# A change to a kernel

A Trainium2 kernel in raw Bass. Each change is traced through the code before it is run; then its result is given, and at the end why.

## The inputs

From the reference program:

~~~python
kernel_name = 'mk_decoder_postln_d1_seqx_r8_faa8b7'
~~~

The reference program's inputs, by name, type and shape:

~~~text
x: float32 [8, 256, 128]
ctx_1024: float32 [8, 256, 128]
L0_attn_ln_w: float32 [128]
L0_attn_ln_b: float32 [128]
L0_attn_W_in: float32 [128, 580]
L0_attn_dt_bias: float32 [4]
L0_attn_A_log: float32 [4]
L0_attn_D: float32 [4]
L0_attn_rms_w: float32 [256]
L0_attn_W_out: float32 [256, 128]
L0_xattn_Wq: float32 [128, 128]
L0_xattn_bq: float32 [128]
L0_xattn_Wk: float32 [128, 128]
L0_xattn_bk: float32 [128]
L0_xattn_Wv: float32 [128, 128]
L0_xattn_bv: float32 [128]
L0_xattn_Wo: float32 [128, 128]
L0_xattn_bo: float32 [128]
L0_ffn_gate_kernel: float32 [128, 8]
L0_ffn_w0: float32 [8, 128, 512]
L0_ffn_w1: float32 [8, 128, 512]
L0_ffn_wo: float32 [8, 512, 128]
~~~

## The kernel

This version passes the check below. Parts that the changes do not touch are left out, as marked.

~~~python
from contextlib import ExitStack
import itertools
import numpy as np
import concourse.bass as bass
from concourse import mybir
F32 = mybir.dt.float32
F32R = mybir.dt.float32r
I32 = mybir.dt.int32
U32 = mybir.dt.uint32
BF16 = mybir.dt.bfloat16
ACT = mybir.ActivationFunctionType
ALU = mybir.AluOpType
AX_X = mybir.AxisListType.X
P = 128
B = 8
S = 256
D = 128
NT = B * S // P
TPS = S // P
DI = 256
NS = 32
NH = 4
HP = DI // NH
ROPE = NS // 2
DZ = 2 * DI + 2 * NS
DIN = DZ + NH
AH = 16
HD = D // AH
GJ = 4
GR = AH // GJ
RING = 4
# ... lines 32 to 38 stand in the diff
BANK = 512
TOPK = 2
T = B * S
SLOT_TILES = TOPK * T // P + NE - 1
LT = T // P
PAIRS = T * TOPK
FULL_BATCHES = (5, 7)
FULL_TILES = [-(-(b * S * TOPK - NE * (P - 1)) // P) for b in FULL_BATCHES]
LAST_PART = len(FULL_BATCHES)
PART_BATCHES = (*FULL_BATCHES, B)
TILE_GROUPS = [slice(t, u) for t, u in zip([0, *FULL_TILES], [*FULL_TILES, SLOT_TILES])]
ROW, ROW_CODE, ROW_WEIGHT = D + 2, D, D + 1
EXPERT_ROWS = T + P
SLOT_ROWS = P + NE * EXPERT_ROWS
W_HEAD, W_REST, W_OUT, W_ALL = 0, 2 * FF, 4 * FF, 6 * FF
W_RING = NT * D // FF
PIECES = 3 * NE
XG, AHEAD = 8, 4
# ... lines 57 to 63 stand in the diff
END_TILES, END_BY_ACT = (0, 2, 6, 10, 14, 16), 12
END_LAST = len(END_TILES) - 2
LAGS = (('load_queries', 12), ('query', 11), ('turn_x1', 10), ('mix_norm', 9), ('mix_residual', 7), ('mix_project', 7), ('turn_mixed', 6))
# ... lines 67 to 74 stand in the diff
    return [slice(e - w, e) for e, w in zip(ends, widths)], ends[-1]
(IDENT, W_IN, LN_W, LN_B, DT_BIAS), N_FIRST = columns(P, DIN, 1, 1, NH)
(W_K, W_V, B_Q, B_K, B_V), N_KV = columns(D, D, 1, 1, D)
(ROPE_CS, W_O_MIX, A_LOG), N_MIX = columns(2 * TPS * 2 * ROPE, 2 * D, NH)
(CAUSAL, BELOW, ABOVE, EXPERT_OFFSET, W_Q, W_O, B_O, D_SKIP, RMS_W, GATE, MASK, CODES, SPARE, IOTA, ROW_BASE, FULL_BASE), N_REST = columns(
    P, P, P, 1, D, D, D, NH, 2, NE, NE, B * TOPK * TPS, SLOT_TILES, SLOT_TILES, 1, 1)
Y_RING = 6
class Queue:
    def __init__(self, engine):
        self.engine, self.reached = engine, {}
    def wait_ge(self, sem, value):
        if self.reached.get(id(sem), 0) < value:
            self.engine.wait_ge(sem, value)
            self.reached[id(sem)] = value
# ... lines 89 to 96 left out
class Bank:
    def __init__(self, queue):
        self.queue, self.sem, self.value = queue, None, 0
    def freed_at(self, sem, value):
        self.sem, self.value = sem, value
# ... lines 102 to 104 left out
def tile_step(t):
    return FIRST_PACE * min(t, FIRST_TILES) + PACE * max(t - FIRST_TILES, 0) - LEADS_IN
def mixer_step(n):
    for stage, lag in LAGS:
        for b in range(B):
            if n == tile_step(TPS * b + TPS - 1) + lag:
                yield stage, b
                if stage == "query":
                    yield "load_keys", b
    for stage, lag in TILE_LAGS:
        for t in range(NT):
            if n == tile_step(t) + lag:
                yield stage, t
def after_attention(n):
    for (stage, lag), sooner in zip(AFTER, SOONER):
        for b in range(B):
            if n == PAIRS_B * (b + 1) + 1 + (sooner if b >= SOON_FROM else lag):
                yield from stage(b)
def whole(name):
    return lambda b: ((name, b),)
def half(name, part):
    return lambda b: ((name, b, part),)
# ... lines 127 to 142 left out
COUNTED = PAIRS_B * FULL_BATCHES[0] + 1 + 15
END_HALVES = {
    0: (("silu_table",), ("weigh", NPAIR // 2 - 1, 0), ("split_x2", B - 2)),
    1: (("weigh", NPAIR // 2 - 1, 1), ("evacuate", B - 1, 1)),
# ... lines 147 to 166 left out
LAST_MIXER = tile_step(NT - 1) + LAGS[0][1]
def front_order():
    yield "norm_inputs", 0
    for i in range(NT + 1):
# ... lines 171 to 176 left out
        elif i >= 2:
# ... lines 178 to 204 left out
def tiles_step(n):
    for stage, lag in (("count_tiles", 1), ("rank_tiles", 2), ("place_tiles", 3)):
        if n == COUNTED + lag:
            yield stage, 0
    if n == NPAIR - 4:
        for i in range(AHEAD):
            yield "load_tile", i
    if n == NPAIR - 2:
        for i in range(TURNED_AHEAD):
            yield "turn_x2", i
        yield "expert_of", 0
def middle_order():
    piece = 0
    for n in range(FIRST_STEP, NPAIR):
        quad, odd = divmod(n, 2)
        exps = n if 0 <= n < NPAIR else None
        maxima = n + LEAD if 0 <= n + LEAD < NPAIR else None
        if exps is not None or maxima is not None:
            yield "scores", exps, maxima
        if exps is not None:
            yield "exps", exps
# ... lines 226 to 234 stand in the diff
            yield "weigh", weighed, odd
            if odd and weighed % GR == GR // 2 - 1:
                yield "evacuate", weighed // GR, 0
        yield from (stage for stage in after_attention(n) if stage[0] not in READY)
        yield from mixer_step(n)
# ... lines 240 to 249 stand in the diff
            yield "unread_step", n
        elif n % PAIRS_B == GR - 1:
            yield "unread_step", n
        if n in UNREAD_IN_MIX:
            yield "unread_in_mix", UNREAD_IN_MIX[n]
    for h, half_tile in enumerate(expert_halves()):
        yield from END_HALVES.get(h, ())
        if 0 <= h - CLEAR_FROM < NE:
            yield "clear_rows", h - CLEAR_FROM
        yield from half_tile
HALF_SET, ZO_SET, E_SET, ZEROS_SET, VALS_ONES, ROUTE_CONSTS, W_OUT_SET = 1, 3, 4, 5, 6, 10, 12
ONE_SET, SP_IN, DT_READY, A_READY, AV_ZERO = 1, 2, 3, 4, 5
SP_EXP, SP_LN, NEG_A_EXP, CS_SET, DEC_SET = 1, 2, 3, 4, 7
SUMS_MM, CS_T = 1, 2
USED, SELECTED, ADDRESSED = 6, 7, 8
RANKED, ADDRESSES = 5, 6
SIGNALS = (
    "consts_g steps_pe steps_v steps_a own_v "
    "var own_g rstd xn xn_t hT proj_mm proj dts rot ctx_t cT kv_mm split_hi split_lo valsb "
    "bc_t bcT score_mm score diff fall xdt skip xdec decay mat state_mm state off_mm "
    "y_mm y_sum y_gated sq yT_t yT rms_in rms out_mm r1 ln1_var ln1_in ln1 x1 x1_t x1T "
    "q_mm max_mm nmax nm_split nm_t nm_out exp_mm probs av_mm av_lo av_hi heads_t o_norm o_t oT wo_mm "
    "r2 ln2_var ln2_in ln2 x2 x2_t x2T rows_x2 gate_mm logit ge topped chosen rank_mm counted w_hi w_lo "
    "xg_t xT_hi xT_lo up_mm sil hid turn_mm hsT_hi hsT_lo down_mm y_half y_add y_x2 y_last "
    "end_var end_in end_scaled end_ln out_act out_dve"
# ... lines 275 to 281 stand in the diff
    ctx = ExitStack()
    with ctx:
        def sb(name, shape, dt=F32):
            return ctx.enter_context(nc.sbuf_tensor(name, shape, dt))
        psum = ctx.enter_context(nc.psum_tensor("banks", [P, 8, BANK], F32))
        def bank(n, k=1):
            return psum[:, n, :] if k == 1 else psum[:, n:n + k, :].rearrange("p k n -> p (k n)")
        s = {name: ctx.enter_context(nc.semaphore(f"s_{name}")) for name in SIGNALS}
        a = {name: ctx.enter_context(nc.semaphore(f"a_{name}")) for name in ARRIVALS}
        TE, V, C, G = nc.tensor, nc.vector, nc.scalar, nc.gpsimd
        EXPS, MAXIMA, AV, MISC, Y_SUMS, MIX = bank(0, 2), bank(2, 2), bank(4), bank(5), bank(6), bank(7)
        first, kv, rest = sb("first", [P, N_FIRST]), sb("kv", [P, N_KV]), sb("rest", [P, N_REST])
        ident, w_in, dt_bias = first[:, IDENT], first[:, W_IN], first[:, DT_BIAS]
        wk, wv, bv = kv[:, W_K], kv[:, W_V], kv[:, B_V]
        causal, after, before = rest[:, CAUSAL], rest[:, BELOW], rest[:, ABOVE]
# ... lines 297 to 300 left out
        stats = sb("stats", [P, NT, 6])
        mv = sb("mv", [P, NT, 2])
        rstd = sb("rstd", [P, NT])
        minus_half = sb("minus_half", [P, NT // 2])
        rs_u = sb("rs_u", [P, NT])
        end_mean = sb("end_mean", [P, NT])
        one = sb("one", [P, 1])
        scores_in = sb("scores_in", [P, 2 * RING, GR, S], F32R)
        keys, queries = scores_in[:, 0:RING], scores_in[:, RING:2 * RING]
        probs_all = sb("probs_all", [P, 4, 2, TPS, S])
        vals = sb("vals", [P, NT, AH, HD + 1])
        cT = sb("cT", [P, 2, S])
        x1 = sb("x1", [P, NT, D])
# ... lines 314 to 321 stand in the diff
        mv2 = sb("mv2", [P, TPS, 2])
        rs2 = sb("rs2", [P, TPS])
        logit = sb("logit", [P, TPS, NE])
        top = sb("top", [P, TPS, 8])
        topi = sb("topi", [P, TPS, 8], U32)
        choice = sb("choice", [P, TOPK, TPS, NE])
        chosen = sb("chosen", [P, TPS, NE], BF16)
        before_b = sb("before_b", [P, P], BF16)
        ones_b = sb("ones_b", [P, P], BF16)
        count = sb("count", [P, NE])
        picked = sb("picked", [P, TOPK, TPS, NE])
        rows = sb("rows", [P, 2, TOPK, TPS, ROW])
        zeros = sb("zeros", [P, ROW])
# ... lines 335 to 411 left out
        hs_at = RING * GR * S
# ... lines 413 to 418 left out
        def probs(n):
            return probs_all[:, n % 4]
        def in_group(t):
            return slice(32 * (t % GROUP), 32 * (t % GROUP) + NS), t // GROUP
        def tiles(ap):
            return ap.rearrange("b (t p) d -> p (b t) d", p=P)
        def y_rows(k):
            return y_dram[Y_RING * P + k * T:Y_RING * P + (k + 1) * T].rearrange("(p t) d -> p t d", t=NT)
        def end_groups():
            for g in range(END_LAST + 1):
                yield g, slice(END_TILES[g], END_TILES[g + 1])
        W_FIRST, W_KV, W_REST_N = 16, 16, 16 * 2
        INIT = 16 * 3
# ... lines 432 to 437 stand in the diff
            return bank(6, 2) if second_slot(n) else MAXIMA
        def up_bank(i, j):
            return bank(2 * ((i + 1) % 2) + j)
        def hidden_bank(i):
            return bank(4) if i < TURNED_ALONE else bank(4 + i % 2)
        def tile_sums(part):
            sums = bank(2) if part == 0 else MISC
            at = sums[0:1, P:P + 2 * P].rearrange("p (i c) -> p i c", i=2)[:, :, 0:len(range(SLOT_TILES)[TILE_GROUPS[part]])]
            return sums[:, 0:1], at
        def tile_counts(part):
            if part:
                return count[:, :], used_s[:, :]
            return bank(2)[:, 2 * NE:3 * NE], bank(2)[:, NE:NE + 1]
# ... lines 451 to 460 left out
        def sync_program():
            q, SY = Queue(nc.sync), nc.sync
            def load_tiles(dst, name, t0, n, sem):
                SY.dma_start(dst[:, t0:t0 + n, :], tiles(A[name])[:, t0:t0 + n, :]).then_inc(sem, 16)
# ... lines 465 to 467 left out
            SY.dma_start(mix_params[:, :], A["mix"]).then_inc(a["w_rest"], 16)
# ... lines 469 to 471 left out
            SY.dma_start(rest[:, :], A["rest"]).then_inc(a["w_rest"], 16)
            q.wait_ge(s["consts_g"], ZO_SET)
            for i, dram in enumerate((q_dram, k_dram)):
                SY.dma_start(dram.rearrange("b p c q -> p c b q")[:, 3],
                             zo[:, i, :].unsqueeze(1).to_broadcast([P, B, S])).then_inc(a["init_dram"], 16)
            q.wait_ge(s["consts_g"], ZEROS_SET)
            SY.dma_start(slots_dram[0:P, :], zeros[:, :]).then_inc(a["init_dram"], 16)
            def keys_values(b):
# ... lines 480 to 482 left out
                SY.dma_start(k_dram[b, :, 0:3:2, :], head.unsqueeze(1).to_broadcast([P, 2, S])).then_inc(a[f"kw{slot}"], 16)
                q.wait_ge(s["split_lo"], b + 1)
                SY.dma_start(k_dram[b, :, 1, :], rest).then_inc(a[f"kw{slot}"], 16)
            def query(b):
# ... lines 487 to 490 left out
                SY.dma_start(q_dram[b, :, 0:2, :], head.unsqueeze(1).to_broadcast([P, 2, S])).then_inc(a[f"qw{slot}"], 16)
                SY.dma_start(q_dram[b, :, 2, :], rest).then_inc(a[f"qw{slot}"], 16)
            def load_keys(b):
                r = b % RING
                q.wait_ge(a[f"kw{b % 2}"], 32 * (b // 2 + 1))
                q.wait_ge(a["init_dram"], INIT)
                q.wait_ge(s["exp_mm"], PAIRS_B * (b - RING + 1))
                for j in range(GJ):
                    src = k_dram[b, 32 * j:32 * j + 32].rearrange("(r d) c q -> (d c) r q", r=GR)
                    SY.dma_start(keys[32 * j:32 * j + 32, r, :, :].bitcast(F32), src).then_inc(a[f"kr{r}"], 16)
            def load_queries(b):
                r = b % RING
                q.wait_ge(a[f"qw{b % 2}"], 32 * (b // 2 + 1))
                q.wait_ge(a["init_dram"], INIT)
                q.wait_ge(s["exp_mm"], PAIRS_B * (b - RING + 1))
# ... lines 506 to 516 stand in the diff
            def load_sums(t):
                if t < TURNED_SUMS:
                    return
                q.wait_ge(a["cs_out"], 16)
                q.wait_ge(s["decay"], t - 3)
                src = cs_dram[NH * t:NH * (t + 1)].rearrange("(o h) l -> o (h l)", o=1).to_broadcast([P, NH * P])
                SY.dma_start(cs_wide[:, t % 4].rearrange("p h l -> p (h l)"), src).then_inc(a[f"cs{t % 4}"], 16)
            def clear_rows(e):
                q.wait_ge(s["steps_v"], 3 * LAST_PART + USED)
                at = SY.value_load(clear_at[0:1, e:e + 1], min_val=0, max_val=SLOT_ROWS - P)
                SY.dma_start(slots_dram[bass.ds(at, P), :], zeros[:, :]).then_inc(a["init_dram"], 16)
            def load_tile(i):
                q.wait_ge(s["steps_v"], tile_ready(i))
                for r in range(2):
# ... lines 531 to 533 left out
                q.wait_ge(s["exp_mm"], PAIRS_B * (FULL_BATCHES[0] + 1))
                q.wait_ge(s["y_x2"], i - XG + 1)
                at = SY.value_load(tile_at[0:1, 1, i:i + 1], min_val=0, max_val=SLOT_ROWS - P)
                SY.dma_start(xg[:, i % XG, :], slots_dram[bass.ds(at, P), :]).then_inc(a[f"g{i % XG}"], 16)
            def load_weights(n):
                e, i = divmod(n, 3)
                r = n % W_RING
# ... lines 541 to 544 left out
                q.wait_ge(s["w_lo"], n - W_RING + 1)
                if i < 2:
                    SY.dma_start(w_raw[:, r, :], A[f"L0_ffn_w{i}"][e]).then_inc(a[f"e{r}"], 16)
                else:
                    SY.dma_start(w_raw[:, r, :].rearrange("p (c d) -> p c d", c=FC),
                                 A["L0_ffn_wo"][e].rearrange("(c p) d -> p c d", p=P)).then_inc(a[f"e{r}"], 16)
            stages = dict(keys_values=keys_values, query=query, load_keys=load_keys, load_queries=load_queries,
                          maxima_out=maxima_out, load_weights=load_weights, sums=sums, load_sums=load_sums,
                          clear_rows=clear_rows, load_tile=load_tile)
            for order in (front_order, middle_order):
                for stage, *at in order():
                    if stage in stages:
                        stages[stage](*at)
            all_scattered(q)
            for g, tt in end_groups():
                SY.dma_start(y_back[0][:, tt, :], y_rows(0)[:, tt, :]).then_inc(end_rows(g), 16)
            for g, tt in end_groups():
                q.wait_ge(s["out_act"], min(tt.stop, END_BY_ACT))
                q.wait_ge(s["out_dve"], tt.stop - END_BY_ACT)
                SY.dma_start(tiles(out)[:, tt, :], x2[:, tt, :]).then_inc(a["out_done"], 16)
            q.wait_ge(a["out_done"], 16 * (END_LAST + 1))
        def tensor_program():
            q = Queue(nc.tensor)
            misc, mix_bank = Bank(q), Bank(q)
            misc.freed_at(s["fall"], TURNED_SUMS)
# ... lines 570 to 628 left out
            def unread_step(n):
# ... lines 630 to 634 left out
                if n in (ALL_MAXIMA - 1, ALL_MAXIMA):
                    q.wait_ge(s["nmax"], NPAIR - 1)
                    TE.matmul(MIX[:, 0:S], ident, kv[:, 0:S], start=True, stop=True)
                    return
                if n > ALL_MAXIMA:
                    q.wait_ge(s["nmax"], NPAIR)
# ... lines 641 to 643 left out
                for _ in range(1 + (n > 4 and n % PAIRS_B < GR)):
# ... lines 645 to 655 left out
            def mix_matrix(t):
                b, k = divmod(t, TPS)
                if k == 0:
# ... lines 659 to 664 left out
                    mix_bank.freed_at(s["state"], b + 1)
            def mix(t):
                b, k = divmod(t, TPS)
# ... lines 668 to 682 left out
            def turn_mixed(b):
# ... lines 684 to 691 left out
                mix_bank.freed_at(s["yT"], b + 1)
            def mix_project(b):
# ... lines 694 to 700 left out
                mix_bank.freed_at(s["r1"], TPS * (b + 1))
            def turn_x1(b):
# ... lines 703 to 707 left out
                mix_bank.freed_at(s["x1T"], b + 1)
            def query(b):
# ... lines 710 to 712 left out
                mix_bank.freed_at(s["split_lo"], B + b + 1)
            def maximum(n, k, i):
                b, pr = divmod(n, PAIRS_B)
                ring, (r, half) = b % RING, divmod(pr, 2)
                j = 2 * half + i
                rows_j = slice(32 * j, 32 * j + 32)
                return TE.matmul(maxima_of(n)[:, i * BANK + k * S:i * BANK + (k + 1) * S],
                                 queries[rows_j, ring, r, k * P:(k + 1) * P], keys[rows_j, ring, r, :],
                                 start=True, stop=True, tile_position=(32 * j, 0))
            def exponent(n, k, i):
                b, pr = divmod(n, PAIRS_B)
                ring, (r, half) = b % RING, divmod(pr, 2)
                j = 2 * half + i
                rows_j = slice(32 * j, 32 * j + 32)
                return TE.matmul(EXPS[:, i * BANK + k * S:i * BANK + (k + 1) * S],
                                 keys[rows_j, ring, r, k * P:(k + 1) * P], queries[rows_j, ring, r, :],
                                 start=True, stop=True, tile_position=(32 * j, 0))
            def scores(n, later):
                if later is not None:
                    b = later // PAIRS_B
                    q.wait_ge(a[f"qr{b % RING}"], 64 * (b // RING + 1))
                    q.wait_ge(a[f"kr{b % RING}"], 64 * (b // RING + 1))
                    slots = 2 if later - LEAD > LAST_MIXER else 1
                    q.wait_ge(s["nmax"], later - slots + 1)
                    if second_slot(later):
                        q.wait_ge(s["y_sum"], NT)
# ... lines 739 to 746 stand in the diff
                        last = k == TPS - 1 and i == 1
                        if n is not None:
                            m = exponent(n, k, i)
                            if last:
                                m.then_inc(s["exp_mm"], 1)
                        if later is not None:
# ... lines 753 to 766 stand in the diff
                    q.wait_ge(s["probs"], 2 * quad + 2)
                    q.wait_ge(s["steps_v"], AV_ZERO)
                    q.wait_ge(s["av_lo"], (quad // 2 + 1) // 2)
                    q.wait_ge(s["av_hi"], quad // 2 // 2)
                for j in range(GJ):
                    m = TE.matmul(AV[32 * j:32 * j + HD + 1, r % 2 * S:(r % 2 + 1) * S],
                                  vals[:, TPS * b + k, GR * j + r, :], probs(2 * quad + j // 2)[:, j % 2, k, :],
                                  start=k == 0, stop=k == 1, tile_position=(0, 32 * j))
                if k == 1:
                    m.then_inc(s["av_mm"], 1)
            def divide(b, half):
                q.wait_ge(s["av_lo"], b + 1)
                q.wait_ge(s["av_hi"], b + 1)
                misc.wait()
                for g in range(4):
                    m = TE.transpose(MISC[:, g * P:(g + 1) * P], avT[:, g * S + half * P:g * S + (half + 1) * P], ident)
                m.then_inc(s["heads_t"], 1)
                misc.freed_at(s["o_norm"], TPS * b + half + 1)
            def turn_heads(b):
                q.wait_ge(s["o_norm"], TPS * b + 2)
                misc.wait()
                for k in range(TPS):
                    m = TE.transpose(MISC[:, k * P:(k + 1) * P], o_sb[:, k, :], ident)
                m.then_inc(s["o_t"], 1)
                misc.freed_at(s["oT"], b + 1)
            def out_project(b):
                misc.wait()
                q.wait_ge(a["w_rest"], W_REST_N)
                for k in range(TPS):
                    TE.matmul(MISC[:, k * P:(k + 1) * P], causal[0:1, :], bo[0:1, :], start=True, stop=False)
                    if k == 0:
                        q.wait_ge(s["oT"], b + 1)
                    m = TE.matmul(MISC[:, k * P:(k + 1) * P], oT[:, k * P:(k + 1) * P], wo[:, :], start=False, stop=True)
                m.then_inc(s["wo_mm"], 1)
                misc.freed_at(s["r2"], b + 1)
            def split_x2(b):
                misc.wait()
# ... lines 804 to 806 left out
                for k in range(TPS):
                    m = TE.transpose(MISC[:, k * P:(k + 1) * P], x2[:, TPS * b + k, :], ident)
                m.then_inc(s["x2_t"], 1)
                misc.freed_at(s["x2T"], b + 1)
            def gate_top(b):
                misc.wait()
                q.wait_ge(s["x2T"], b + 1)
                for k in range(TPS):
                    for rows in COLUMN_HALVES:
                        m = TE.matmul(MISC[rows, k * NE:(k + 1) * NE], x2T[:, k * P + rows.start:k * P + rows.stop], gate[:, :],
                                      start=True, stop=True, tile_position=(0, rows.start))
                m.then_inc(s["gate_mm"], 1)
                misc.freed_at(s["logit"], b + 1)
            def rank_chosen(b):
                q.wait_ge(s["chosen"], b + 1)
                q.wait_ge(s["consts_g"], ROUTE_CONSTS)
                misc.wait()
                for t in range(TPS):
                    for u in range(t):
                        TE.matmul(MISC[:, t * NE:(t + 1) * NE], ones_b[:, :], chosen[:, u, :], start=u == 0, stop=False)
                    TE.matmul(MISC[:, t * NE:(t + 1) * NE], before_b[:, :], chosen[:, t, :], start=t == 0, stop=True)
                for t in range(TPS):
                    m = TE.matmul(MISC[:, TPS * NE:(TPS + 1) * NE], ones_b[:, :], chosen[:, t, :],
                                  start=t == 0, stop=t == TPS - 1)
                m.then_inc(s["rank_mm"], 1)
                misc.freed_at(s["counted"], b + 1)
            def rank_tiles(part):
                q.wait_ge(s["steps_v"], 3 * part + USED)
                q.wait_ge(s["consts_g"], ROUTE_CONSTS)
                if part == 0:
                    q.wait_ge(s["nmax"], NPAIR)
                else:
                    misc.wait()
                TE.matmul(tile_sums(part)[0], before_b[:, :], used_b[:, :], start=True, stop=True).then_inc(s["steps_pe"], 1)
                if part:
                    misc.freed_at(s["steps_v"], 3 * part + SELECTED)
            def place_tiles(part):
                at, tiles_of = tile_sums(part)[1], TILE_GROUPS[part]
                q.wait_ge(s["steps_v"], 3 * part + SELECTED)
                if part:
                    misc.wait()
                    misc.freed_at(s["steps_v"], 3 * part + ADDRESSED)
                TE.matmul(at[:, 0, :], rest[:, EXPERT_OFFSET], to_slots[:, tiles_of], start=True, stop=True)
                TE.matmul(at[:, 1, :], rest[:, ROW_BASE], to_slots[:, tiles_of], start=True, stop=True).then_inc(s["steps_pe"], 1)
            def turn_x2(i):
                q.wait_ge(a[f"g{i % XG}"], 16 * (i // XG + 1))
                q.wait_ge(s["nmax"], NPAIR)
# ... lines 854 to 860 left out
            def up(i):
# ... lines 862 to 864 left out
                q.wait_ge(s["w_lo"], PIECES)
                if i == 1:
                    q.wait_ge(s["probs"], NPAIR)
# ... lines 868 to 874 left out
            def turn_hidden(i):
# ... lines 876 to 880 left out
                if i == TURNED_ALONE:
                    misc.wait()
# ... lines 883 to 901 left out
            for stage, *at in front_order():
                if stage in front:
                    front[stage](*at)
            middle = dict(unread_step=unread_step, unread_in_mix=unread_in_mix, mix_matrix=mix_matrix, mix=mix, turn_mixed=turn_mixed, mix_project=mix_project,
                          turn_x1=turn_x1, query=query, scores=scores, maxima_out=maxima_out, weigh=weigh,
# ... lines 907 to 909 left out
            for stage, *at in middle_order():
                if stage in middle:
                    middle[stage](*at)
        def vector_program():
# ... lines 914 to 945 left out
            def rotate(b):
                tt = slice(TPS * b, TPS * b + TPS)
# ... lines 948 to 993 left out
            def mix(t):
                b, k = divmod(t, TPS)
# ... lines 996 to 1026 left out
                    V.bn_aggr(mv1[:, bb, k, :], st1[:, k, :]).then_inc(s["ln1_var"], 1)
            def mix_norm(b):
                bb = b % 2
                q.wait_ge(s["ln1"], b + 1)
                for k in range(TPS):
                    V.tensor_scalar(x1[:, TPS * b + k, :], r1[:, bb, k, :], mv1[:, bb, k, 0:1], rs1[:, bb, k:k + 1],
                                    ALU.subtract, ALU.mult).then_inc(s["x1"], 1)
            def query(b):
                slot = b % 2
                q.wait_ge(s["split_hi"], B + b + 1)
                V.scalar_tensor_tensor(split_qk[:, slot, 1, :], MIX[:, S:2 * S], kv[:, B_Q],
                                       split_qk[:, slot, 0, :].bitcast(F32), ALU.add, ALU.subtract).then_inc(s["split_lo"], 1)
            def maxima(n):
                b, pr = divmod(n, PAIRS_B)
# ... lines 1041 to 1047 stand in the diff
                if half:
                    q.wait_ge(s["av_mm"], GR * (b + 1))
                    q.wait_ge(s["heads_t"], TPS * b)
                    q.wait_ge(a["init_dram"], INIT)
                    V.tensor_copy(avT[:, BANK:], AV).then_inc(s["av_hi"], 1)
            def divide(b, half):
                av = MISC.rearrange("p (r j c) -> p r j c", r=GR, c=32)
                q.wait_ge(s["heads_t"], TPS * b + half + 1)
                q.wait_ge(s["o_norm"], TPS * b + half)
                own.step(V.reciprocal(rec[:, :].rearrange("p (r j) -> p r j", r=GR), av[:, :, :, HD]))
                own.settle()
                q.wait_ge(s["o_t"], b)
                V.tensor_tensor(o_sb[:, half, :].rearrange("p (j r d) -> p r j d", r=GR, d=HD), av[:, :, :, 0:HD],
                                rec[:, :].rearrange("p (r j) -> p r j", r=GR).unsqueeze(3).to_broadcast([P, GR, GJ, HD]),
                                ALU.mult).then_inc(s["o_norm"], 1)
            def out_project(b):
# ... lines 1064 to 1066 left out
                V.tensor_tensor(r2, MISC[:, 0:S].rearrange("p (k d) -> p k d", k=TPS), x1[:, TPS * b:TPS * b + TPS, :],
# ... lines 1068 to 1080 left out
            def gate_top(b):
                q.wait_ge(s["gate_mm"], b + 1)
                V.tensor_copy(logit[:, :, :].rearrange("p t e -> p (t e)"), MISC[:, 0:TPS * NE]).then_inc(s["logit"], 1)
# ... lines 1084 to 1100 left out
            def rank_chosen(b):
                codes = rest[:, CODES].rearrange("p (b n) -> p b n", b=B)
                row = rows[:, b % 2]
                ranks, total = MISC[:, 0:TPS * NE].rearrange("p (t e) -> p t e", e=NE), MISC[:, TPS * NE:(TPS + 1) * NE]
                scratch = MISC[:, S:S + 2 * P]
# ... lines 1106 to 1130 left out
            def count_tiles(part):
                q.wait_ge(s["counted"], PART_BATCHES[part])
                if part == LAST_PART:
                    own.step(V.tensor_copy(clear_at[:, :], count[:, :]))
                counts, used = tile_counts(part)
                if part == 0:
# ... lines 1137 to 1142 left out
                first_row = rest[:, ROW_BASE if part == LAST_PART else FULL_BASE]
# ... lines 1144 to 1146 left out
            def rank_tiles(part):
                ranks, tiles_of = tile_sums(part)[0], TILE_GROUPS[part]
                n = tiles_of.stop - tiles_of.start
                q.wait_ge(s["steps_pe"], 2 * part + RANKED)
# ... lines 1151 to 1153 left out
                V.scalar_tensor_tensor(to_slots[:, tiles_of], iota[:, 0:n], slot_tile[:, :],
                                       tile_counts(part)[1].to_broadcast([P, n]), ALU.is_equal, ALU.mult).then_inc(s["steps_v"], 1)
                if part < LAST_PART:
                    q.wait_ge(s["steps_v"], 3 * part + SELECTED)
                    own.step(V.tensor_reduce(in_full[:, :], to_slots[:, 0:tiles_of.stop], AX_X, ALU.add))
            def place_tiles(part):
                q.wait_ge(s["steps_pe"], 2 * part + ADDRESSES)
                V.tensor_copy(tile_at[:, :, TILE_GROUPS[part]], tile_sums(part)[1]).then_inc(s["steps_v"], 1)
# ... lines 1162 to 1192 left out
            for stage, *at in front_order():
                if stage in front:
                    front[stage](*at)
# ... lines 1196 to 1201 left out
            for stage, *at in middle_order():
                if stage in middle:
                    middle[stage](*at)
# ... lines 1205 to 1224 left out
        def scalar_program():
            q = Queue(nc.scalar)
            C.dma_start(first[:, :], A["first"]).then_inc(a["w_first"], 16)
            C.dma_start(kv[:, :], A["kv"]).then_inc(a["w_kv"], 16)
            C.preload_act_table_set("silu_and_others")
            def turn_normed(t):
# ... lines 1231 to 1234 left out
                C.activation(hT[:, slot, :], bank(slot)[:, 0:P], ACT.Identity,
                             bias=first[:, LN_B], scale=first[:, LN_W]).then_inc(s["hT"], 1)
            def project(t):
                q.wait_ge(s["proj_mm"], t + 1)
                C.activation(proj[:, t, :], bank(2 + 2 * (t % 2), 2)[:, 0:DZ], ACT.Silu).then_inc(s["proj"], 1)
            def turn_context(b):
                q.wait_ge(s["ctx_t"], b + 1)
                q.wait_ge(s["kv_mm"], 2 * (b - 1))
                C.activation(cT[:, b % 2, :], bank(6)[:, 0:S], ACT.Identity).then_inc(s["cT"], 1)
            def keys_values(b):
# ... lines 1245 to 1248 left out
                C.activation(split_qk[:, slot, 0, :], bank(7)[:, 0:S], ACT.Identity, bias=kv[:, B_K]).then_inc(s["split_hi"], 1)
            def softplus():
                C.preload_act_table_set("natural_log_exp_and_others")
                q.wait_ge(s["steps_v"], SP_IN)
                q.wait_ge(s["steps_v"], ONE_SET)
                C.activation(sp_e[:, :], sp_d[:, :], ACT.Exp).then_inc(s["steps_a"], 1)
                q.wait_ge(s["steps_a"], SP_EXP)
                C.activation(sp_l[:, :], sp_e[:, :], ACT.Ln, bias=one[:, :]).then_inc(s["steps_a"], 1)
                q.wait_ge(a["w_rest"], W_REST_N)
                C.activation(neg_a[:, :], neg_a[:, :], ACT.Exp).then_inc(s["steps_a"], 1)
            def turn_bc(g):
                q.wait_ge(s["bc_t"], g + 1)
                C.activation(bcT[:, g].rearrange("p i l -> p (i l)"), bank(g)[:, 0:2 * P], ACT.Identity).then_inc(s["bcT"], 1)
            def sums():
                q.wait_ge(s["steps_pe"], SUMS_MM)
                C.activation(cs_rows[:, :], bank(6)[0:NT * NH, 0:P], ACT.Identity).then_inc(s["steps_a"], 1)
                C.activation(dec[:, :, :].rearrange("p t h -> p (t h)"), bank(7)[:, 0:NT * NH], ACT.Exp).then_inc(s["steps_a"], 1)
                q.wait_ge(s["steps_pe"], CS_T)
                turned = bank(6)[:, P:P + NT * NH]
                C.activation(cs[:, :, :].rearrange("p t h -> p (t h)"), turned, ACT.Identity).then_inc(s["steps_a"], 1)
                C.activation(ecs[:, :, :].rearrange("p t h -> p (t h)"), turned, ACT.Exp).then_inc(s["steps_a"], 1)
            def mix_exps(t):
                wide = cs_wide[:, t % 4].rearrange("p h l -> p (h l)")
                if t < TURNED_SUMS:
                    q.wait_ge(s["steps_pe"], CS_T + t + 1)
                    for h in range(NH):
                        fall = C.activation(cs_wide[:, t, h, :], sums_turned(t)[:, h * P:(h + 1) * P], ACT.Relu,
                                            scale=-1.0, bias=cs[:, t, h:h + 1])
                    fall.then_inc(s["fall"], 1)
                else:
                    q.wait_ge(s["diff"], t + 1 - TURNED_SUMS)
                    C.activation(wide, wide, ACT.Relu, scale=-1.0).then_inc(s["fall"], 1)
                q.wait_ge(s["fall"], t + 1)
                q.wait_ge(s["y_mm"], t - 2)
                C.activation(decay[:, t % 3].rearrange("p h l -> p (h l)"), wide,
                             ACT.Exp, scale=-1.0).then_inc(s["decay"], 1)
            def mix_matrix(t):
                b, k = divmod(t, TPS)
                if k == 0:
# ... lines 1288 to 1290 left out
                    C.activation(state[at, :], MIX[at, 0:DI], ACT.Identity).then_inc(s["state"], 1)
            def mix_square(t):
                b, k = divmod(t, TPS)
# ... lines 1294 to 1296 left out
                C.activation(ysq[:, :], y[:, b % 2, k, :], ACT.Square, accum_out=ss[:, b % 2, k:k + 1]).then_inc(s["sq"], 1)
            def turn_mixed(b):
                q.wait_ge(s["yT_t"], b + 1)
                q.wait_ge(s["out_mm"], b)
                C.activation(yT[:, :, :, :].rearrange("p k c l -> p (k c l)"), MIX, ACT.Identity).then_inc(s["yT"], 1)
            def turn_x1(b):
                q.wait_ge(s["x1_t"], b + 1)
                q.wait_ge(s["q_mm"], b)
                C.activation(x1T[:, :], MIX[:, 0:S], ACT.Identity).then_inc(s["x1T"], 1)
            def query(b):
                slot = b % 2
                q.wait_ge(s["q_mm"], b + 1)
                if b < 2:
# ... lines 1310 to 1320 stand in the diff
                C.activation(probs(n).rearrange("p j k q -> p (j k q)"), EXPS, ACT.Exp,
                             scale=SCALE).then_inc(s["probs"], 1)
            def evacuate(b, half):
                if half == 0:
                    q.wait_ge(s["av_mm"], GR * b + GR // 2)
                    q.wait_ge(s["heads_t"], TPS * b)
                    q.wait_ge(a["init_dram"], INIT)
                    C.activation(avT[:, 0:BANK], AV, ACT.Identity).then_inc(s["av_lo"], 1)
            def turn_heads(b):
                q.wait_ge(s["o_t"], b + 1)
                q.wait_ge(s["wo_mm"], b)
                C.activation(oT, MISC[:, 0:S], ACT.Identity).then_inc(s["oT"], 1)
            def split_x2(b):
                q.wait_ge(s["x2_t"], b + 1)
                q.wait_ge(s["gate_mm"], b)
                C.activation(x2T[:, :], MISC[:, 0:S], ACT.Identity).then_inc(s["x2T"], 1)
                q.wait_ge(s["x2"], TPS * (b + 1))
                q.wait_ge(a[f"slots{b % 2}"], 16 * TOPK * TPS * (b // 2))
                C.activation(rows[:, b % 2, :, :, 0:D], x2[:, TPS * b:TPS * b + TPS, :].unsqueeze(1).to_broadcast([P, TOPK, TPS, D]),
                             ACT.Identity).then_inc(s["rows_x2"], 1)
            def split_weights(n):
                e, i = divmod(n, 3)
                raw = w_raw[:, n % W_RING, :]
                if i < 2:
                    head = w_split[:, e, W_HEAD + i * FF:W_HEAD + (i + 1) * FF]
                else:
                    raw = raw.rearrange("p (c d) -> p c d", c=FC)
                    head = w_split[:, e, W_OUT:].rearrange("p (c h d) -> p c h d", c=FC, h=2)[:, :, 0, :]
                q.wait_ge(a[f"e{n % W_RING}"], 16 * (n // W_RING + 1))
                C.activation(head, raw, ACT.Identity).then_inc(s["w_hi"], 1)
            def silu_table():
                C.preload_act_table_set("silu_and_others")
            def turn_x2(i):
                q.wait_ge(s["xg_t"], i + 1)
                q.wait_ge(s["up_mm"], i - XT + 1)
                C.activation(xT[:, i % XT, 0, :], shared(i)[1], ACT.Identity).then_inc(s["xT_hi"], 1)
            def up(i):
# ... lines 1358 to 1360 left out
                C.activation(sil[:, slot, :], up_bank(i, 0), ACT.Silu).then_inc(s["sil"], 1)
            def turn_hidden(i):
# ... lines 1363 to 1365 left out
                C.activation(hsT[:, i % HS, 0, :], hidden_bank(i), ACT.Identity).then_inc(s["hsT_hi"], 1)
            def down(i):
# ... lines 1368 to 1370 left out
                C.activation(y_half[:, i % 2, :], shared(i)[0][:, D:2 * D], ACT.Identity, scale=xg[:, i % XG, ROW_WEIGHT:ROW]).then_inc(s["y_half"], 1)
            front = dict(turn_normed=turn_normed, project=project, turn_context=turn_context, keys_values=keys_values,
                         softplus=softplus, turn_bc=turn_bc, sums=sums)
            for stage, *at in front_order():
                if stage in front:
                    front[stage](*at)
            middle = dict(mix_exps=mix_exps, mix_matrix=mix_matrix, mix_square=mix_square, turn_mixed=turn_mixed, turn_x1=turn_x1, query=query, maxima_out=maxima_out, exps=exps, evacuate=evacuate,
                          turn_heads=turn_heads, split_x2=split_x2, split_weights=split_weights, silu_table=silu_table,
                          turn_x2=turn_x2, up=up, turn_hidden=turn_hidden, down=down)
            for stage, *at in middle_order():
                if stage in middle:
                    middle[stage](*at)
            all_scattered(q)
            for g, tt in end_groups():
                C.dma_start(y_back[1][:, tt, :], y_rows(1)[:, tt, :]).then_inc(end_rows(g), 16)
            for g, tt in end_groups():
# ... lines 1387 to 1389 left out
                for t in range(tt.start, min(tt.stop, END_BY_ACT)):
                    C.activation(x2[:, t, :], x2[:, t, :], ACT.Identity, scale=rstd[:, t:t + 1],
                                 bias=end_mean[:, t:t + 1]).then_inc(s["out_act"], 1)
        def pool_program():
            q = Queue(nc.gpsimd)
            own = Own(q, s["own_g"])
            def norm_inputs(g):
                tt = slice(4 * g, 4 * g + 4)
# ... lines 1398 to 1415 left out
            def scale_inputs(t):
                b, k = divmod(t, TPS)
# ... lines 1418 to 1431 left out
            def mix(t):
                b, k = divmod(t, TPS)
# ... lines 1434 to 1439 left out
                q.wait_ge(s["rms_in"], b + 1)
                q.wait_ge(s["r1"], TPS * (b - 1))
                G.tensor_tensor(rms[:, bb, :], ss[:, bb, :], minus_half[:, 0:TPS], ALU.pow).then_inc(s["rms"], 1)
            def mix_residual(b):
                bb = b % 2
                q.wait_ge(s["ln1_var"], TPS * (b + 1))
                G.tensor_scalar(mv1[:, bb, :, 1], mv1[:, bb, :, 1], 1.0, 0.25 * 1e-5, ALU.mult, ALU.add).then_inc(s["ln1_in"], 1)
                q.wait_ge(s["ln1_in"], b + 1)
                q.wait_ge(s["x1"], TPS * (b - 1))
                G.tensor_tensor(rs1[:, bb, :], mv1[:, bb, :, 1], minus_half[:, 0:TPS], ALU.pow).then_inc(s["ln1"], 1)
            def out_project(b):
                q.wait_ge(s["ln2_var"], TPS * (b + 1))
                G.tensor_scalar(mv2[:, :, 1], mv2[:, :, 1], 1.0, 1e-5, ALU.mult, ALU.add).then_inc(s["ln2_in"], 1)
# ... lines 1453 to 1464 stand in the diff
                q.wait_ge(s["counted"], b)
                q.wait_ge(s["consts_g"], E_SET)
                G.tensor_tensor(gap[:, :], top[:, :, 1], top[:, :, 0], ALU.subtract).then_inc(s["ge"], 1)
                q.wait_ge(s["ge"], 2 * b + 1)
                G.tensor_tensor(gap_e[:, :], base_e[:, :], gap[:, :], ALU.pow).then_inc(s["ge"], 1)
                if b >= CHOSEN_BY_POOL:
                    return
                q.wait_ge(a["w_rest"], W_REST_N)
                for i in range(TOPK * TPS):
                    k, t = divmod(i, TPS)
                    own.step(G.tensor_scalar(choice[:, k, t], iota[:, 0:NE], topi[:, t, k:k + 1], None, ALU.is_equal))
                own.settle()
                G.tensor_tensor(chosen[:, :, :], choice[:, 0], choice[:, 1], ALU.add).then_inc(s["chosen"], 1)
# ... lines 1478 to 1483 left out
            def split_weights(n):
                e, i = divmod(n, 3)
                raw = w_raw[:, n % W_RING, :]
                if i < 2:
                    head, rest = (w_split[:, e, c + i * FF:c + (i + 1) * FF] for c in (W_HEAD, W_REST))
                else:
                    raw = raw.rearrange("p (c d) -> p c d", c=FC)
                    head, rest = (w_split[:, e, W_OUT:].rearrange("p (c h d) -> p c h d", c=FC, h=2)[:, :, h, :] for h in range(2))
                q.wait_ge(s["w_hi"], n + 1)
                G.tensor_tensor(rest, raw, head.bitcast(F32), ALU.subtract).then_inc(s["w_lo"], 1)
# ... lines 1494 to 1510 left out
            for stage, *at in front_order():
                if stage == "norm_inputs":
# ... lines 1513 to 1520 left out
            middle = dict(mask_decays=mask_decays, scale_inputs=scale_inputs, mix=mix, turn_mixed=turn_mixed,
                          mix_residual=mix_residual, out_project=out_project, split_maxima=split_maxima, choose=choose, place_chosen=place_chosen,
                          split_weights=split_weights, down=down)
            for stage, *at in middle_order():
                if stage in middle:
                    middle[stage](*at)
# ... lines 1527 to 1589 left out
~~~

## The check

Each version is built for the chip and then run in the instruction-level simulator with its race detector on. The run must end, and the outputs must be finite and agree with the reference within bounds. A version can fail by a data race, a semaphore race, a deadlock, NaN or inf, wrong values, a read of memory that it has not written, or a refusal by the build. The simulator fills memory that was never written with NaN and refuses most reads of bytes that still belong to an earlier tile.

## Change 1, to the kernel above

~~~diff
--- before.py
+++ after.py
@@ -32,7 +32,9 @@
 NP = 4
 PAIRS_B = AH // 2
 NPAIR = PAIRS_B * B
-LEAD = 13
+LEAD = 7
+ROWS_OUT = PAIRS_B // 2
+ROW_GROUPS = NPAIR // ROWS_OUT
 NE = 8
 FF = 512
 FC = FF // P
@@ -57,7 +59,7 @@
 LAST_ADDED = SLOT_TILES - 3
 XT, TURNED_AHEAD, DOWN_LAG, HS = 3, 2, 3, 3
 SCALE = 1.0 / float(np.sqrt(np.float32(HD)))
-LEADS_IN = 33
+LEADS_IN = 27
 FIRST_TILES, FIRST_PACE, PACE = 7, 3, 4
 GROUP = 4
 TURNED_SUMS = 2
@@ -67,8 +69,8 @@
 TILE_LAGS = (('mix_square', 5), ('mix', 3), ('mix_matrix', 0), ('mix_exps', -1), ('scale_inputs', -5), ('mask_decays', -3), ('load_sums', -10))
 ALL_MAXIMA = NPAIR - LEAD
 FIRST_STEP, UNREAD_FROM = -LEADS_IN - 10, -LEADS_IN
-SPLIT_LAG, ROWS_LAG = 0, 3
-UNREAD_IN_MIX = {1: S, 4: S, 5: P, 8: 3 * P, 9: S, 13: 3 * P, 16: 3 * P, 17: 3 * P, 21: S, 24: 3 * P}
+SPLIT_LAG, ROWS_LAG = 0, 1
+UNREAD_IN_MIX = {7: S, 10: S, 11: P, 14: 3 * P, 15: S, 19: 3 * P, 22: 3 * P, 23: 3 * P, 27: S, 30: 3 * P}
 COLUMN_HALVES = (slice(0, P // 2), slice(P // 2, P))
 def columns(*widths):
     ends = list(itertools.accumulate(widths))
@@ -226,9 +228,9 @@
         if maxima is not None:
             yield "maxima", maxima
         for stage, lag in (("split_maxima", SPLIT_LAG), ("maxima_out", ROWS_LAG)):
-            b, late = divmod(n + LEAD + 1 - lag, PAIRS_B)
-            if not late and 1 <= b <= B:
-                yield stage, b - 1
+            g, late = divmod(n + LEAD + 1 - lag, ROWS_OUT)
+            if not late and 1 <= g <= ROW_GROUPS:
+                yield stage, g - 1
         yield from (stage for stage in after_attention(n) if stage[0] in READY)
         weighed = quad - 1
         if 0 <= weighed < NPAIR // 2:
@@ -240,10 +242,11 @@
         if n == LAST_MIXER + 4:
             for i in range(W_RING):
                 yield "load_weights", i
-        elif n >= LAST_MIXER + 6 and piece < PIECES:
-            yield "split_weights", piece
-            if W_RING <= piece + 2 < PIECES:
-                yield "load_weights", piece + 2
+        elif n >= LAST_MIXER + 6:
+            for piece in range(piece, min(piece + 1 + (n >= NPAIR - 4), PIECES)):
+                yield "split_weights", piece
+                if W_RING <= piece + 2 < PIECES:
+                    yield "load_weights", piece + 2
             piece += 1
         yield from tiles_step(n)
         if UNREAD_FROM <= n < 4 and n != 2 or n >= ALL_MAXIMA - 1:
@@ -275,7 +278,7 @@
 ).split()
 ARRIVALS = (
     "rows0 rows1 rows2 rows3 ctx_g0 ctx_g1 w_first w_kv w_rest init_dram cs_out cs0 cs1 cs2 cs3 kw0 kw1 kr0 kr1 kr2 kr3 qw0 qw1 "
-    "qr0 qr1 qr2 qr3 mr0 mr1 mr2 mr3 e0 e1 e2 e3 slots0 slots1 g0 g1 g2 g3 g4 g5 g6 g7 "
+    "qr0 qr1 qr2 qr3 mr e0 e1 e2 e3 slots0 slots1 g0 g1 g2 g3 g4 g5 g6 g7 "
     "y_out0 y_out1 y_out2 y_out3 y_out4 y_out5 out_done"
 ).split()
 def build(nc, A, out):
@@ -314,8 +317,8 @@
         avT = sb("avT", [P, 2 * BANK])
         r2_oT = sb("r2_oT", [P, 2 * S])
         nm = sb("nm", [P, 2, TPS, AH])
-        nm_parts = sb("nm_parts", [P, TPS, GJ, 2, GR], F32R)
-        nm_rows = sb("nm_rows", [2 * AH, S], F32R)
+        nm_parts = sb("nm_parts", [P, TPS, GJ, 2, GR // 2], F32R)
+        nm_rows = sb("nm_rows", [AH, S], F32R)
         rec = sb("rec", [P, AH])
         o_sb = sb("o_sb", [P, TPS, D])
         st2 = sb("st2", [P, TPS, 6])
@@ -432,6 +435,9 @@
         MAX_ROWS = 16
         def sums_turned(t):
             return (AV, MISC)[t]
+        def rows_group(g):
+            b, part = divmod(g, 2)
+            return b, slice(part * GR // 2, (part + 1) * GR // 2)
         def second_slot(n):
             return n - LEAD > LAST_MIXER and (n - LEAD - LAST_MIXER) % 2 == 1
         def maxima_of(n):
@@ -506,11 +512,11 @@
                 for j in range(GJ):
                     src = q_dram[b, 32 * j:32 * j + 32].rearrange("(r d) c q -> (d c) r q", r=GR)
                     SY.dma_start(queries[32 * j:32 * j + 32, r, :, :].bitcast(F32), src).then_inc(a[f"qr{r}"], 16)
-            def maxima_out(b):
-                r = b % RING
-                q.wait_ge(s["nm_out"], b + 1)
-                q.wait_ge(s["nmax"], PAIRS_B * (b + 1))
-                SY.dma_start(queries[3:P:16, r, :, :].bitcast(F32), nm_rows[:, :].bitcast(F32)).then_inc(a[f"mr{r}"], 16)
+            def maxima_out(g):
+                b, rs = rows_group(g)
+                q.wait_ge(s["nm_out"], g + 1)
+                q.wait_ge(s["nmax"], ROWS_OUT * (g + 1))
+                SY.dma_start(queries[3:P:16, b % RING, rs, :].bitcast(F32), nm_rows[:, :].bitcast(F32)).then_inc(a["mr"], 16)
             def sums():
                 q.wait_ge(s["steps_a"], CS_SET)
                 SY.dma_start(cs_dram, cs_rows[:, :]).then_inc(a["cs_out"], 16)
@@ -739,8 +745,7 @@
                         mix_bank.wait()
                     q.wait_ge(s["score"], GROUP)
                 if n is not None:
-                    b = n // PAIRS_B
-                    q.wait_ge(a[f"mr{b % RING}"], MAX_ROWS * (b // RING + 1))
+                    q.wait_ge(a["mr"], MAX_ROWS * (n // ROWS_OUT + 1))
                     q.wait_ge(s["probs"], n)
                 for k in range(TPS):
                     for i in range(2):
@@ -753,14 +758,14 @@
                             m = maximum(later, k, i)
                             if last:
                                 m.then_inc(s["max_mm"], 1)
-            def maxima_out(b):
-                q.wait_ge(s["nm_split"], 2 * (b + 1))
+            def maxima_out(g):
+                q.wait_ge(s["nm_split"], 2 * (g + 1))
                 misc.wait()
                 for k in range(TPS):
-                    m = TE.transpose(MISC[0:2 * AH, k * P:(k + 1) * P],
+                    m = TE.transpose(MISC[0:AH, k * P:(k + 1) * P],
                                      nm_parts[:, k].rearrange("p j i r -> p (j i r)").bitcast(F32), ident)
                 m.then_inc(s["nm_t"], 1)
-                misc.freed_at(s["nm_out"], b + 1)
+                misc.freed_at(s["nm_out"], g + 1)
             def weigh(quad, k):
                 b, r = divmod(quad, GR)
                 if k == 0:
@@ -1041,7 +1046,7 @@
                 r, half = divmod(pr, 2)
                 most = nm[:, b % 2].rearrange("p k (j r) -> p j k r", r=GR)[:, 2 * half:2 * half + 2, :, r]
                 q.wait_ge(s["max_mm"], n + 1)
-                q.wait_ge(s["nm_split"], 2 * (b - 1))
+                q.wait_ge(s["nm_split"], 4 * (b - 1))
                 V.tensor_reduce(most, maxima_of(n).rearrange("p (j k q) -> p j k q", j=2, k=TPS), AX_X, ALU.max,
                                 negate=True).then_inc(s["nmax"], 1)
             def evacuate(b, half):
@@ -1310,11 +1315,10 @@
                     q.wait_ge(a[f"kw{slot}"], 32 * B // 2)
                 q.wait_ge(a[f"qw{slot}"], 32 * (b // 2))
                 C.activation(split_qk[:, slot, 0, :], MIX[:, S:2 * S], ACT.Identity, bias=kv[:, B_Q]).then_inc(s["split_hi"], 1)
-            def maxima_out(b):
-                q.wait_ge(s["nm_t"], b + 1)
-                if b:
-                    q.wait_ge(a[f"mr{(b - 1) % RING}"], MAX_ROWS * ((b - 1) // RING + 1))
-                C.activation(nm_rows[:, :], MISC[0:2 * AH, 0:S], ACT.Identity).then_inc(s["nm_out"], 1)
+            def maxima_out(g):
+                q.wait_ge(s["nm_t"], g + 1)
+                q.wait_ge(a["mr"], MAX_ROWS * g)
+                C.activation(nm_rows[:, :], MISC[0:AH, 0:S], ACT.Identity).then_inc(s["nm_out"], 1)
             def exps(n):
                 q.wait_ge(s["exp_mm"], n + 1)
                 q.wait_ge(s["av_mm"], n // 2 - 1)
@@ -1453,12 +1457,13 @@
                 q.wait_ge(s["ln2_in"], b + 1)
                 q.wait_ge(s["x2"], TPS * b)
                 G.tensor_tensor(rs2[:, :], mv2[:, :, 1], minus_half[:, 0:TPS], ALU.pow).then_inc(s["ln2"], 1)
-            def split_maxima(b):
-                raw = nm[:, b % 2].rearrange("p k (j r) -> p k j r", r=GR)
-                q.wait_ge(s["nmax"], PAIRS_B * (b + 1))
-                q.wait_ge(s["nm_t"], b)
+            def split_maxima(g):
+                b, rs = rows_group(g)
+                raw = nm[:, b % 2].rearrange("p k (j r) -> p k j r", r=GR)[:, :, :, rs]
+                q.wait_ge(s["nmax"], ROWS_OUT * (g + 1))
+                q.wait_ge(s["nm_t"], g)
                 G.tensor_copy(nm_parts[:, :, :, 0, :], raw).then_inc(s["nm_split"], 1)
-                q.wait_ge(s["nm_split"], 2 * b + 1)
+                q.wait_ge(s["nm_split"], 2 * g + 1)
                 G.tensor_tensor(nm_parts[:, :, :, 1, :], raw, nm_parts[:, :, :, 0, :].bitcast(F32), ALU.subtract).then_inc(s["nm_split"], 1)
             def choose(b):
                 q.wait_ge(s["topped"], TPS * (b + 1))
~~~

### Trace

1. Hunks in order.
- LEAD 13→7; new ROWS_OUT = 4, ROW_GROUPS = 16.
- LEADS_IN 33→27.
- ROWS_LAG 3→1; UNREAD_IN_MIX keys each +6.
- `middle_order`: split_maxima and maxima_out are yielded per group of four pairs; from n = 60 two weight pieces go per step.
- Semaphores mr0..mr3 become one `mr`.
- nm_parts loses half its last dim; nm_rows goes from 32 to 16 partitions.
- New `rows_group`.
- SP maxima_out: half the r range, `a["mr"]`.
- TE scores: new mr wait. TE maxima_out: 16-row transposes into MISC.
- DVE maxima: nm_split factor 2→4.
- ACT maxima_out: mr wait 16g. Pool split_maxima: sliced raw.

2. Group indexing. Pair n has b = n // 8, pr = n % 8, and `r, half = divmod(pr, 2)`. Pairs 8b..8b+3 cover r = 0, 1; pairs 8b+4..8b+7 cover r = 2, 3. `rows_group(g)` gives b = g // 2 and slice(0, 2) or slice(2, 4). So group g holds exactly pairs 4g..4g+3, and `n // ROWS_OUT` names the group of pair n.

3. Does the row order survive? Transposing `nm_parts[:, k]` as (j i r) gives row 4j + 2i + r. The destination `queries[3:P:16, b % RING, rs, :]` has partitions 3, 19, 35, ... = 32j + 16i + 3, then two r, then 256 columns: 8·2·256 = 4096 elements against 16·256 = 4096. Element order is (j, i, r, q) on both sides. The partition step is in dim 0 alone, and r steps along the row. The mapping is right.

4. Operands of split_maxima. raw sliced is [P, 2, 4, 2] with steps 16, 4, 1; nm_parts[:, :, :, 0, :] is [P, 2, 4, 2] with steps 16, 4, 1. The shapes match, with three free dims, as the DVE divide's tensor_tensor also has. Everything is in SBUF, so Pool may touch it. The TE output MISC[0:16, ...] starts at partition 0, in one bank. ACT reads MISC[0:16, 0:256] into nm_rows [16, 256], all of it written by the two k transposes.

5. Schedule of a group. Maxima of pair m are at step m − 7, so the last pair of group g is at 4g − 4. split_maxima with lag 0 needs n + 8 = 4(g + 1), so n = 4g − 4, yielded after "maxima" of that step. maxima_out needs n + 7 = 4(g + 1), so n = 4g − 3. The first reader, scores with exps n = 4g, waits `MAX_ROWS * (n // ROWS_OUT + 1)` = 16(g + 1).
g = 0: −4, −3, read at 0. g = 7: 24, 25, 28. g = 15: 56, 57, 60. Each producer comes earlier in the common order, so there is no cycle here.

6. One semaphore for all row DMAs: can counts of two mix? The DMA page warns that two DMAs in flight on one semaphore can satisfy a wait early. ACT's maxima_out(g) has `q.wait_ge(a["mr"], MAX_ROWS * g)` before it writes nm_rows and increments nm_out; SP issues DMA g only after `q.wait_ge(s["nm_out"], g + 1)`. So DMA g starts after DMA g − 1 has posted its full 16. At g = 0 the value 0 is skipped by Queue. At g = 15 ACT waits 240 and the reader waits 256. Never are two in flight, and that same wait covers reuse of nm_rows.

7. Does the row write hit a maximum matmul still to come? maxima of r = 2, 3 need row 3 as loaded from q_dram. DMA of part 0 writes r = 0, 1 only, after `nmax >= 4(g + 1)`, so its own pairs' matmuls are done. For b = 1, g = 2 goes at step 5 while pairs 12 onward read r = 2, 3: disjoint bytes. Exponents of part 0 at steps 8b..8b+3 run beside the part 1 DMA at 8b + 1, again different r.

8. Ring reload. load_queries(b) waits `exp_mm >= 8(b − 3)`; those exponents waited for mr of their own groups, so the old row DMAs are ordered before the reload. b = 4: tile_step(9) = 21 + 8 − 27 = 2, load_queries at 14, needing exps up to pair 7 (step 7). b = 7: step 38, needing exp_mm 32 (step 31). First maxima of b = 7 are at step 49. b = 0: load at −24 + 12 = −12, maxima at −7. Everything precedes.

9. Reuse of nm and nm_parts. DVE waits `nm_split >= 4 * (b - 1)`: batch b − 2 ends with group 2b − 3, which leaves the count 2(2b − 2) = 4(b − 1). Exact. b = 7 waits 24; group 11 splits at step 40, before 49. nm_parts: split g waits nm_t ≥ g, so transposes of g − 1 are finished; TE waits 2(g + 1), both halves. The second Pool instruction waits 2g + 1, the first one's completion.

10. MISC. Maxima_out now also comes at n % 8 == 1. TE calls `misc.wait()` before and `misc.freed_at(s["nm_out"], g + 1)` after; the next user waits for that. Printed consumers (divide, turn_heads, out_project, gate_top and split_x2 among them) free the bank in the stage of the same name, earlier in the order. Where `counted` is incremented is left out (1106-1130), so that release is not fully visible; the V stage rank_chosen reads MISC itself.

11. Mixer shift. LEADS_IN − LEAD stays 20, so mixer against maxima is unchanged. FIRST_STEP = −37 = tile_step(0) − 10, so load_sums(0) is kept. LAST_MIXER = 26 + 12 = 38. The UNREAD_IN_MIX keys move by 6 with the mixer. The second slot starts at n = 39, as before relative to the mixer. after_attention needs x1 of b = 7: mix_norm is at 26 + 9 = 35, far before 65.

12. The end of maxima against bank 2. Pair 63 comes at step 56; (56 − 38) % 2 = 0, so it uses MAXIMA, banks 2 and 3. count_tiles(0) at 57 writes bank 2 from DVE, after DVE's own reduce of pair 63, which waited max_mm 64. TE rank_tiles(0) waits nmax ≥ 64. unread_step at 56 and 57 writes MIX after nmax ≥ 63; pair 62 used banks 6, 7 and is reduced by then. Later unread matmuls wait nmax 64; their outputs are left out, but such steps already ran beside count_tiles, rank_tiles and place_tiles at 57 to 59.

13. Weight pieces. They start at 44. n = 44..59 give pieces 0..15. At 60 range(16, 18), the loop leaves piece = 17 and `piece += 1` gives 18; 61: 18, 19; 62: 20, 21; 63: 22, 23. All 24 pieces are split, so `w_lo >= PIECES` is reached. load_weights(piece + 2) waits w_lo ≥ piece − 1, met by piece − 2; piece p's load was yielded at piece p − 2. Loads 0..3 come at step 42. Lines 541-544 are left out; the load keeps its distance to the mixer and comes later against the exps.

14. Weighing. Nothing printed fails. The riskiest new access is the half-batch DMA into queries on the single mr semaphore beside running matmuls; it is closed by `q.wait_ge(a["mr"], MAX_ROWS * g)` on ACT together with SP's nm_out wait and the disjoint `rs`. What remains are omitted lines on the unread matmuls and aliased buffers. The forecast is a pass.

Verdict before the run: it passes the check (chance of passing: 87 in 100).

### Result

The version passed the check. It also gave the right result on a Trainium2 chip.

## Why change 1 passed

A near version deadlocked:

~~~text
DeadlockException: Deadlock detected!
simulate(): machine quiescent with 14 timeline(s) still parked — deadlock:
  Core 0: PE is stuck at I-9910 (FusedRegOps, just before kernel.py:874): s_w_lo (Sem183) is 20 and must be >= 24. Everything found on this core that adds to it has run; PL I-9509 (TensorTensor, kernel.py:1497) is the last in program order.
  Core 0: DVE is stuck at I-7119 (TensorTensor, kernel.py:1170): s_sil (Sem188) is 0 and must be >= 1. ACT I-8533 (Activation, kernel.py:1364) would add 1, but ACT is stuck at it; 38 more instructions wou
~~~

From that version to this one:

~~~diff
--- before.py
+++ after.py
@@ -243,8 +243,9 @@
             for i in range(W_RING):
                 yield "load_weights", i
-        elif n >= LAST_MIXER + 6 and piece < PIECES:
-            yield "split_weights", piece
-            if W_RING <= piece + 2 < PIECES:
-                yield "load_weights", piece + 2
+        elif n >= LAST_MIXER + 6:
+            for piece in range(piece, min(piece + 1 + (n >= NPAIR - 4), PIECES)):
+                yield "split_weights", piece
+                if W_RING <= piece + 2 < PIECES:
+                    yield "load_weights", piece + 2
             piece += 1
         yield from tiles_step(n)
~~~

The place most easily broken is the supply of weight pieces. The TE stage `up` has `q.wait_ge(s["w_lo"], PIECES)`, with PIECES = 24, and the printed yields of "split_weights" come only from the `middle_order` loop, which ends at n = 63.

Lowering LEADS_IN from 33 to 27 moves LAST_MIXER from 32 to 38, so the pieces begin at n = 44 instead of 38. One per step then gives 44..63, that is 20 pieces; formerly 38..61 held all 24. The near version has exactly that one-per-step `elif`. Its message says `s_w_lo (Sem183) is 20 and must be >= 24`, and that everything adding to it has run, a Pool TensorTensor being the last in program order. DVE stuck on s_sil, behind a stuck ACT, is likely a consequence.

Here `min(piece + 1 + (n >= NPAIR - 4), PIECES)` yields two pieces at each of 60..63: 16 + 8 = 24. The loop leaves `piece` at the last index yielded and `piece += 1` moves past it, so none is repeated or skipped. The deciding rule, from the code and confirmed by the message, is that the order must emit at least as many increments as the wait asks for.

The trace in hindsight. The forecast was right. Step 13 decided it: it ran the loop by hand, 16 pieces through n = 59, then 16 to 23 over 60..63, and tied the total to `w_lo >= PIECES`. It did not note that the old one-per-step pace would have stopped at 20.

Steps 5, 6, 8, 9 and 11 recount correctly: the last row group is sent at step 57 and read at 60, the waits are 240 and 256, and LAST_MIXER is 38.

Steps 10, 12 and 13 left doubts on omitted lines: the increment of `counted`, the unread outputs, and the start of `load_weights`. The simulator pass shows no fault there in that run, and the chip run gave the right result; neither shows the omitted lines themselves.

To carry over. When a change moves the start of a paced stage inside a step range with a fixed end, count how many items still fit and compare that with the total that a later semaphore wait demands.
